# A change to a kernel

A Trainium2 kernel in raw Bass. Each change is traced through the code before it is run; then its result is given, and at the end why.

## The inputs

The reference program's inputs, by name, type and shape:

~~~text
x: float32 [16, 256, 256]
ctx_1024: float32 [16, 77, 256]
L0_xattn_Wq: float32 [256, 256]
L0_xattn_bq: float32 [256]
L0_xattn_Wkv: float32 [256, 512]
L0_xattn_bkv: float32 [512]
L0_xattn_Wp: float32 [256, 256]
L0_xattn_bp: float32 [256]
L0_ffn_ln_g: float32 [256]
L0_ffn_ln_b: float32 [256]
L0_ffn_router_w: float32 [256, 8]
L0_ffn_eg: float32 [8, 256]
L0_ffn_eb: float32 [8, 256]
L0_ffn_W1: float32 [8, 256, 1024]
L0_ffn_b1: float32 [8, 1024]
L0_ffn_W2: float32 [8, 256, 1024]
L0_ffn_b2: float32 [8, 1024]
L0_ffn_Wo: float32 [8, 1024, 256]
L0_ffn_bo: float32 [8, 256]
~~~

## The kernel

This version passes the check below. Parts that the changes do not touch are left out, as marked.

~~~python
from contextlib import ExitStack
import numpy as np
import concourse.bass as bass
from concourse import mybir
from concourse.alu_op_type import AluOpType as ALU
F32 = mybir.dt.float32
F32R = mybir.dt.float32r
BF16 = mybir.dt.bfloat16
I32 = mybir.dt.int32
U32 = mybir.dt.uint32
ACTF = mybir.ActivationFunctionType
AXX = mybir.AxisListType.X
P = 128
BATCH, SEQ, D = 16, 256, 256
CTX = 77
HEADS, HD = 16, 16
EXPERTS, HIDDEN = 8, 1024
EPS = 1e-5
CLIP_OUT = 10000.0
CLIP_GATE = 20.0
TOKENS = BATCH * SEQ
NT = TOKENS // P
PAIRS = NT // 2
DC = D // P
HC = HIDDEN // P
HPC = HEADS // DC
HPB = HPC // 2
HALF = HPB * HD
KEYS = HEADS * CTX
KB = -(-KEYS // P)
TAIL = KEYS - (KB - 1) * P
BLOCK_HEADS = 3
VW = HD + 1
WIDTH = 512
ROW_HALF = 256
Z_TOKEN, Z_G1, Z_G2, Z_FIRST, ZW = D, D + 1, D + 2, D + 3, D + 4
CAP = TOKENS + ROW_HALF
ROWS = TOKENS + ROW_HALF
EARLY_TILES = 20
N_EARLY = -(-(2 * P * EARLY_TILES - EXPERTS * (WIDTH - 1)) // WIDTH)
N_FULL = (2 * TOKENS // ROW_HALF - EXPERTS) // 2
MIN_HALF = 2 * TOKENS // ROW_HALF - 2 * N_FULL
MAX_HALF = (2 * TOKENS + EXPERTS * (ROW_HALF - 1)) // ROW_HALF - 2 * N_FULL
N_LATE = N_FULL - N_EARLY
TYPES = "F" * N_EARLY + "FH" * MIN_HALF + "F" * (N_LATE - MIN_HALF) + "H" * (MAX_HALF - MIN_HALF)
MAX_TILES = len(TYPES)
MIN_TILES = N_FULL + MIN_HALF
LAG = 4
HR = 4
UNITS = [8 if t == "F" else 4 for t in TYPES]
SUBS = [4 if t == "F" else 2 for t in TYPES]
XBANKS = [2 if t == "F" else 1 for t in TYPES]
def starts(counts):
    return [sum(counts[:j]) for j in range(len(counts) + 1)]
UNIT0, SUB0, XBANK0 = starts(UNITS), starts(SUBS), starts(XBANKS)
YBANK0 = XBANK0
UNIT_OF = [(j, u) for j in range(MAX_TILES) for u in range(UNITS[j])]
SPLIT_AT = {"FF": {1: [(0, 2, 0)], 2: [(0, 2, 1)], 3: [(1, 1, 0)], 4: [(1, 1, 1)], 5: [(1, 0, 0)],
# ... lines 59 to 68 stand in the diff
    pieces = SPLIT_AT[(TYPES[j:] + "H")[0:2]].get(u, [])
    if TYPES[j - 1:j + 1] == "FH":
        pieces = [piece for piece in pieces if piece[0:2] != (0, 2)]
    return [(j + d, w, c) for d, w, c in pieces if j + d < MAX_TILES and (more or d == 0)]
def split_order(tiles):
    order = [(0, w, c) for pieces in FIRST_PIECES.values() for w, c in pieces]
    for j, u in UNIT_OF[0:UNIT0[tiles]]:
        order += splits(j, u, j + 1 < tiles)
    return {piece: k for k, piece in enumerate(order)}
PIECE = {tiles: split_order(tiles) for tiles in range(MIN_TILES, MAX_TILES + 1)}
def pieces_done(j, w, c=1, more=True):
    return PIECE[MAX_TILES if more else j + 1][j, w, c] + 1
NTHR_E, NTHR_H, NTHR_P = 2 * P * EARLY_TILES // WIDTH, TOKENS // ROW_HALF, TOKENS // WIDTH
C_IDENT = 0
C_TRI = C_IDENT + P
C_IOTA = C_TRI + P
C_VMASK = C_IOTA + P
C_TOKEN = C_VMASK + KB * BLOCK_HEADS
C_THR_E = C_TOKEN + NT
C_THR_H = C_THR_E + NTHR_E
C_THR_P = C_THR_H + NTHR_H
C_BASE = C_THR_P + NTHR_P
C_OFF = C_BASE + EXPERTS
C_ADD = C_OFF + 2 * EXPERTS
C_SIGN = C_ADD + 3
C_END = C_SIGN + 6
X_G, X_B, X_B1, X_B2, X_E = 0, DC, 2 * DC, 2 * DC + HC, 2 * DC + 2 * HC
X_END = X_E + 1
def block_heads(i):
    first = i * P // CTX
    last = min(i * P + P - 1, KEYS - 1) // CTX
    return first, last - first + 1
def constants():
    c = np.zeros((P, C_END), np.float32)
    p = np.arange(P)
    c[:, C_IDENT:C_IDENT + P] = np.eye(P)
    c[:, C_TRI:C_TRI + P] = p[:, None] < p[None, :]
    c[:, C_IOTA:C_IOTA + P] = p[None, :]
    for i in range(KB):
        first, n = block_heads(i)
        for j in range(BLOCK_HEADS):
# ... lines 110 to 125 left out
PR, ZR = 4, 4
# ... lines 127 to 130 left out
LATE_GATES = PAIRS - 3
SCORES_OF_BATCH = 8
def misc_turns():
    order = []
    for i in range(FIRST_ROUND, LAST_ROUND + 1):
# ... lines 136 to 142 left out
        uses += [("place", i // 2 - 4)] if even and 0 <= i // 2 - 4 < PAIRS else []
# ... lines 144 to 149 left out
    for i, u in order:
        side = 1 if i >= OVERLAP + LAG else 1 - side
# ... lines 152 to 154 left out
def build(nc, a, out):
    with ExitStack() as ctx:
        scope = [ctx]
        def sb(name, shape, dt=F32):
            return scope[-1].enter_context(nc.sbuf_tensor(name, shape, dt))
# ... lines 160 to 169 left out
        f_x1, f_put = sems("f_x1_", 3), sems("f_put", ZR)
        f_dump, f_pad, f_scatter = sem("f_dump"), sem("f_pad"), sem("f_scatter")
# ... lines 172 to 200 left out
        (w_high, w_low, rows_t_mm, rows_scaled, rows_high, rows_low, gate_mm, up_mm, down_mm,
         gate_out, gate_clipped, silu_made, hid_made, hid_clipped, hid_high, hid_low, y_added,
         y_clipped, y_scaled, first_found, part_gates, gate_known, token_kept) = (
            sem(n) for n in ("w_high", "w_low", "rows_t_mm", "rows_scaled", "rows_high",
                             "rows_low", "gate_mm", "up_mm", "down_mm", "gate_out",
                             "gate_clipped", "silu_made", "hid_made", "hid_clipped", "hid_high",
                             "hid_low", "y_added", "y_clipped", "y_scaled", "first_found",
# ... lines 208 to 265 left out
        q_h = [sb(f"q_h{i}", [P, DC, SEQ], F32R) for i in range(2)]
        q_l = [sb(f"q_l{i}", [P, DC, SEQ], F32R) for i in range(2)]
        v_blocks = [sb(f"v_blocks{i}", [P, KB, BLOCK_HEADS, VW]) for i in range(2)]
        probs = [sb(f"probs{i}", [P, HEADS, CTX]) for i in range(2)]
        probs_t = [sb(f"probs_t{i}", [P, KB, P]) for i in range(2)]
        zeros = sb("zeros", [P, D])
        qk_bias = sb("qk_bias", [P, 2 * DC])
        bq_scaled = sb("bq_scaled", [P, DC])
        maxes = [sb(f"maxes{i}", [P, HEADS]) for i in range(2)]
        wp = sb("wp", [P, DC, D])
        rows = sb("rows", [P, 4, D])
        bv_row, bp_row, g_row, b_row = (rows[:, i, :] for i in range(4))
        xs = [sb(f"xs{i}", [P, D]) for i in range(XR)]
        attn = [sb(f"attn{i}", [P, D]) for i in range(2)]
        attn_t = [sb(f"attn_t{i}", [P, DC, P]) for i in range(2)]
        recip = [sb(f"recip{i}", [P, HEADS]) for i in range(2)]
        x1 = [sb(f"x1_{i}", [P, D]) for i in range(3)]
        y = [sb(f"y{i}", [P, D]) for i in range(2)]
        router = sb("router", [P, DC, EXPERTS])
        xf = [sb(f"xf{i}", [P, D]) for i in range(XFR)]
        xf_t = [sb(f"xf_t{i}", [P, DC, P]) for i in range(2)]
        z = [sb(f"z{i}", [P, 2, ZW]) for i in range(ZR)]
        stats = sb("stats", [P, 3, MV, 6])
        mv = sb("mv", [P, MV, 3, 2])
        root = sb("root", [P, 3])
        scale = sb("scale", [P, MV, 2, 3])
        shift = sb("shift", [P, MV, 3])
        logits = [sb(f"logits{i}", [P, EXPERTS]) for i in range(2)]
        best = sb("best", [P, NT, 8])
        best_idx = [sb(f"best_idx{i}", [P, 2, 8], U32) for i in range(2)]
        pick = [sb(f"pick{i}", [P, 2, 2]) for i in range(2)]
        chosen = [sb(f"chosen{i}", [P, 2, 2, EXPERTS]) for i in range(2)]
        place = sb("place", [P, 2, 2, EXPERTS])
        gates = sb("gates", [P, NT])
        gate_sum = sb("gate_sum", [P, NT])
        scope.pop().close()
        gate_in = [sb(f"gate_in{i}", [P, WIDTH]) for i in range(3)]
        hid = [sb(f"hid{i}", [P, WIDTH]) for i in range(2)]
        hh = [sb(f"hh{i}", [P, WIDTH], F32R) for i in range(HR)]
        hl = [sb(f"hl{i}", [P, WIDTH], F32R) for i in range(HR)]
        xh[1] = sb("xh1", [P, DC, WIDTH], F32R)
# ... lines 307 to 313 stand in the diff
        misc, (last_on_bank6, last_on_bank7) = misc_turns()
        misc_read = {"ctx": lambda b: (ctx_t_out, b + 1), "attn": lambda i: (attn_t_out, i + 1),
                     "q": lambda b: (q_out, 2 * b + 2), "proj": lambda i: (x1_made, i + 1),
                     "xn": lambda i: (xn_t_out, i + 1), "logits": lambda i: (logits_out, i + 1),
                     "k": lambda b: (k_out, 2 * b + 2), "v": lambda b: (v_added, b + 1),
                     "xf": lambda i: (xf_t_out, i + 1), "rows": lambda c: (rows_scaled, c + 1),
                     "place": lambda p: (place_read, p + 1)}
        def misc_of(name, i):
            return misc_bank[misc[name, i][0]]
        def row_bank(j, c):
            if j == 0:
                return misc_of("rows", c)
            return banks[2] if j == 1 or c == 0 else banks[7]
        def rstd_of(kind, i):
            r = i + {0: -5, 1: 2, 2: 4}[kind]
            return r, r % MV
        def puts(s, upto):
            return 64 * ((upto - s + ZR - 1) // ZR)
        def tiles_from(e, tile, count, body, ending):
            if tile + 1 == MAX_TILES:
                body(tile, False)
                ending(tile + 1)
            elif tile + 1 < MIN_TILES:
                body(tile, True)
                tiles_from(e, tile + 1, count, body, ending)
            else:
                with e.If(count > tile + 1):
                    body(tile, True)
                    tiles_from(e, tile + 1, count, body, ending)
                with e.Else():
                    body(tile, False)
                    ending(tile + 1)
        def sync_program(e):
            def load_x(i):
                if i >= XR:
                    e.wait_ge(x1_made, i - XR + 1)
                e.dma_start(xs[i % XR][:, :], a["x"][i * P:(i + 1) * P, :]).then_inc(f_x[i % XR], 16)
            def load_ctx(b):
                if b >= 2:
                    e.wait_ge(ctx_t_mm, b - 1)
                e.dma_start(cs[b % 2][:, :], a["ctx"][b * CTX:(b + 1) * CTX, :]).then_inc(
                    f_ctx[b % 2], 16)
            def load_weights(fl, dst, n):
                e.dma_start(dst[:, :, :], a[n].rearrange("(c p) n -> p c n", p=P)).then_inc(fl, 16)
# ... lines 358 to 384 left out
            def load_row(fl, k, n):
                e.dma_start(rows[:, k, :], a[n].broadcast_to([P, D])).then_inc(fl, 16)
# ... lines 387 to 438 left out
            def load_matrix(j, w):
                if j:
                    e.wait_ge(w_low, pieces_done(j - 1, w))
                src = src_of[w][bass.ds(expert[j], 1)]
                if w == 2:
                    e.dma_start(raw[w][:, :, :].rearrange("p a (m n) -> p a m n", n=D),
                                src.rearrange("e p a m n -> (e p) a m n")).then_inc(f_raw[w], 16)
                else:
                    e.dma_start(raw[w][:, :, :], src.rearrange("e p c n -> (e p) c n")).then_inc(
                        f_raw[w], 16)
            def load_rows(j):
# ... lines 450 to 453 left out
                n = SUBS[j]
                e.dma_start(zg[j % 2][:, 0:n, :], z_rows[bass.ds(row[j], n * P), :].rearrange(
                    "(s p) d -> p s d", p=P)).then_inc(f_zg[j % 2], 16)
            def wait_puts(upto):
                for s, fl in enumerate(f_put):
                    e.wait_ge(fl, puts(s, upto))
            for i in range(FIRST_ROUND, OVERLAP + 2):
                nb = i // 2 + 1
                batch = 0 <= nb < BATCH
                if i == EARLY_TILES + 8:
                    e.wait_ge(early_known, 1)
                    load_expert(0)
                    load_matrix(0, 1)
                if 8 <= i + 7 < NT:
                    load_x(i + 7)
                load_rest(i)
                if batch and i % 2:
                    load_values(nb)
                    if nb + 2 < BATCH:
                        load_ctx(nb + 2)
                if i == EARLY_TILES + 9:
                    load_matrix(0, 0)
                    wait_puts(EARLY_TILES // 2)
                    load_rows(0)
                if i == EARLY_TILES + 10:
                    load_matrix(0, 2)
                    e.wait_ge(q_mm, BATCH)
                    e.wait_ge(v_mm, BATCH)
                    load_expert(1)
                    load_rows(1)
                if 0 <= i - 2 < NT:
                    store_x1(i - 2)
                if batch and i % 2 == 0:
                    if nb == 0:
                        spread_keys(nb)
                    store_values(nb)
                    if nb:
                        spread_keys(nb)
            load_matrix(1, 1)
            load_matrix(1, 0)
            def write_pads():
                e.wait_ge(pads_known, 1)
# ... lines 496 to 502 stand in the diff
                    e.wait_ge(full_known, 1)
                load_expert(j)
                if j == 3:
# ... lines 506 to 512 stand in the diff
                load_matrix(tiles - 1, 2)
                for fl in f_raw:
                    e.wait_ge(fl, 16 * tiles)
                for s, fl in enumerate(f_par):
                    e.wait_ge(fl, 32 * ((tiles - s + PR - 1) // PR))
                for s, fl in enumerate(f_zg):
                    e.wait_ge(fl, 16 * ((tiles - s + 1) // 2))
            for j in range(2, 4):
                tile(j)
            e.wait_ge(half_known, 1)
            count = e.value_load(tile_count[0:1, 0:1], min_val=MIN_TILES, max_val=MAX_TILES)
            tiles_from(e, 4, count, tile, ending)
        def pool_program(e):
            steps, kept = [0], [0]
            def stepped(instruction):
                steps[0] += 1
                instruction.then_inc(rstd_step, 1)
                e.wait_ge(rstd_step, steps[0])
            def make_xf(i):
                e.wait_ge(y_made, i + 1)
                if i == 0:
                    e.wait_ge(f_rows, 32)
                if i >= XFR:
                    e.wait_ge(xf_t_mm, i - XFR + 1)
                    e.wait_ge(z_made, i - XFR + 1)
                e.tensor_tensor(xf[i % XFR][:, :], y[i % 2][:, :], g_row, ALU.mult).then_inc(
                    xf_part, 1)
                e.wait_ge(xf_part, i + 1)
                e.tensor_tensor(xf[i % XFR][:, :], xf[i % XFR][:, :], b_row, ALU.add).then_inc(
                    xf_made, 1)
            def roots(r):
                q = r % MV
                if 0 <= r + 5 < NT:
                    e.wait_ge(x_var, r + 6)
                if 0 <= r - 2 < NT:
                    e.wait_ge(x1_var, r - 1)
                if 0 <= r - 4 < NT:
                    e.wait_ge(xf_var, r - 3)
                stepped(e.tensor_tensor(root[:, :], mv[:, q, :, 1], const[:, C_ADD:C_ADD + 3],
                                        ALU.add))
                stepped(e.tensor_tensor(root[:, :], root[:, :], half[:, :], ALU.pow))
# ... lines 554 to 583 left out
            def put_rows(p):
# ... lines 585 to 588 left out
                for t in range(2):
                    for k in range(2):
                        e.indirect_dma_start(
                            out=z_rows, out_offset=bass.IndirectOffsetOnAxis(
                                ap=slot[:, 2 * p + t, k:k + 1], axis=0),
                            in_=z[p % ZR][:, t, :], in_offset=None,
                            bounds_check=EXPERTS * CAP - 1, oob_is_err=True).then_inc(
                                f_put[p % ZR], 16)
# ... lines 597 to 600 left out
            for i in range(2):
                e.memset(v_sb[i][:, :, HD:VW], 1.0).then_inc(ones_ready, 1)
            e.memset(mv[:, :, :, :], 1.0).then_inc(mv_ready, 1)
            e.wait_ge(half_ready, 1)
            e.wait_ge(mv_ready, 1)
            e.wait_ge(f_const, 32)
            def keep(j):
                n, info = SUBS[j], zg[j % 2]
                e.wait_ge(f_zg[j % 2], 16 * (j // 2 + 1))
                e.wait_ge(f_par[j % PR], 32 * (j // PR + 1))
                if j >= 4:
                    e.wait_ge(f_scatter, 16 * SUB0[j - 3])
                    e.wait_ge(y_scaled, SUB0[j - 3])
                e.tensor_copy(token[j % 4][:, 0:n], info[:, 0:n, Z_TOKEN].bitcast(I32)).then_inc(
                    token_kept, 1)
                if j:
                    e.wait_ge(gate_known, j)
                e.tensor_scalar(is_first[:, 0, 0:n], info[:, 0:n, Z_FIRST],
                                par[j % PR][:, X_E:X_E + 1], None, ALU.is_equal).then_inc(
                                    first_found, 1)
                e.tensor_scalar(is_first[:, 1, 0:n], info[:, 0:n, Z_FIRST],
                                par[j % PR][:, X_E:X_E + 1], 1.0, ALU.is_equal,
                                ALU.subtract).then_inc(first_found, 1)
                e.wait_ge(first_found, 2 * j + 2)
                for k, col in enumerate((Z_G1, Z_G2)):
                    e.tensor_tensor(is_first[:, k, 0:n], is_first[:, k, 0:n], info[:, 0:n, col],
                                    ALU.mult).then_inc(part_gates, 1)
                e.wait_ge(part_gates, 2 * j + 2)
                e.tensor_tensor(gate[j % 4][:, 0:n], is_first[:, 0, 0:n], is_first[:, 1, 0:n],
                                ALU.subtract).then_inc(gate_known, 1)
            def scatter(j):
                if j == 0:
                    e.wait_ge(f_dump, 16 * (ROW_HALF // P))
                    for s, fl in enumerate(f_x1):
                        e.wait_ge(fl, 16 * ((NT - s + 2) // 3))
                e.wait_ge(token_kept, j + 1)
                for s in range(SUBS[j]):
                    e.wait_ge(y_scaled, SUB0[j] + s + 1)
                    if j and s == 0:
                        e.wait_ge(f_scatter, 16 * SUB0[j])
# ... lines 641 to 647 stand in the diff
                    make_xf(i - 3)
                if i % 2 and 0 <= i // 2 + 1 < BATCH:
                    spread_values(i // 2 + 1)
                if i <= NT + 3:
                    roots(i)
                if 0 <= i < NT:
                    add_bp(i)
                p = i // 2 - 5
                if i % 2 == 0 and 0 <= p < LATE_GATES - 1:
                    put_rows(p)
                if i == NT + 4:
                    put_rows(LATE_GATES - 1)
                    keep(0)
            for p in range(LATE_GATES, PAIRS):
                put_rows(p)
            def tile(j, more=True):
                if more:
                    keep(j + 1)
                if j:
                    scatter(j - 1)
            def ending(tiles):
                scatter(tiles - 1)
                e.wait_ge(f_scatter, 16 * SUB0[tiles])
            for j in range(2):
                tile(j)
            e.wait_ge(half_known, 1)
            count = e.value_load(tile_count[0:1, 0:1], min_val=MIN_TILES, max_val=MAX_TILES)
            tiles_from(e, 2, count, tile, ending)
        def act_program(e):
            def ctx_t(b):
                e.wait_ge(ctx_t_mm, b + 1)
                if b:
                    e.wait_ge(v_mm, b)
                e.activation(c_t[:, :, :], misc_of("ctx", b)[:, 0:DC * CTX].rearrange(
                    "p (c k) -> p c k", c=DC), ACTF.Copy).then_inc(ctx_t_out, 1)
            def keys(b):
                ps = misc_of("k", b)
                e.wait_ge(k_mm, b + 1)
                if b:
                    e.wait_ge(k_low, b)
# ... lines 688 to 690 left out
                for m in range(DC):
                    e.activation(k_t[:, m, :], ps[:, m * CTX:(m + 1) * CTX], ACTF.Identity,
                                 bias=qk_bias[:, DC + m:DC + m + 1]).then_inc(k_out, 1)
                e.wait_ge(k_out, 2 * b + 2)
                e.activation(k_parts[:, 0, :, :], k_t[:, :, :], ACTF.Copy).then_inc(k_high, 1)
            def xn_t_copy(i):
# ... lines 697 to 700 left out
                e.activation(xn_t[b % 2][:, :, s * P:(s + 1) * P],
                             misc_of("xn", i)[:, 0:DC * P].rearrange("p (c k) -> p c k", c=DC),
                             ACTF.Copy).then_inc(xn_t_out, 1)
            def queries(b):
# ... lines 705 to 710 left out
                for m in range(DC):
                    e.activation(q_t[:, m, :], ps[:, m * SEQ:(m + 1) * SEQ], ACTF.Identity,
# ... lines 713 to 716 left out
                e.activation(q_h[b % 2][:, :, :], q_t[:, :, :], ACTF.Copy).then_inc(q_high, 1)
            def exp_scores(i, m):
                e.wait_ge(less_max, 4 * i + 2 * m + 2)
                part = probs[i % 2][:, m * HPC:(m + 1) * HPC, :]
                e.activation(part, part, ACTF.Exp).then_inc(exp_made, 1)
            def probs_t_copy(i, g):
# ... lines 723 to 727 left out
                if g < 2:
                    e.activation(probs_t[i % 2][:, k0:k0 + 4, :],
                                 ps[:, :].rearrange("p (j k) -> p j k", k=P),
                                 ACTF.Copy).then_inc(probs_t_out, 1)
                else:
                    e.activation(probs_t[i % 2][:, k0, :], ps[:, 0:P], ACTF.Copy)
                    e.activation(probs_t[i % 2][0:TAIL, k0 + 1, :], ps[0:TAIL, P:2 * P],
                                 ACTF.Copy).then_inc(probs_t_out, 1)
            def attn_t_copy(i):
# ... lines 737 to 739 left out
                e.activation(attn_t[i % 2][:, :, :],
                             misc_of("attn", i)[:, 0:DC * P].rearrange("p (c k) -> p c k", c=DC),
                             ACTF.Copy).then_inc(attn_t_out, 1)
            def xf_t_copy(i):
# ... lines 744 to 746 left out
                e.activation(xf_t[i % 2][:, :, :],
                             misc_of("xf", i)[:, 0:DC * P].rearrange("p (c k) -> p c k", c=DC),
                             ACTF.Copy).then_inc(xf_t_out, 1)
            def logits_copy(i):
# ... lines 751 to 753 left out
                e.activation(logits[i % 2][:, :], misc_of("logits", i)[:, 0:EXPERTS],
                             ACTF.Copy).then_inc(logits_out, 1)
            def make_xn(i):
# ... lines 757 to 760 left out
                e.activation(xn[i % 2][:, :], xs[i % XR][:, :], ACTF.Identity,
                             bias=shift[:, q, 0:1], scale=scale[:, q, 0, 0:1]).then_inc(xn_made, 1)
            def make_y(i):
# ... lines 764 to 767 left out
                e.activation(y[i % 2][:, :], x1[i % 3][:, :], ACTF.Identity,
                             bias=shift[:, q, 1:2], scale=scale[:, q, 0, 1:2]).then_inc(y_made, 1)
            def make_z(i):
# ... lines 771 to 773 left out
                if p >= ZR and t == 0:
                    e.wait_ge(f_put[p % ZR], puts(p % ZR, p - ZR + 1))
                e.activation(z[p % ZR][:, t, 0:D], xf[i % XFR][:, :], ACTF.Identity,
                             bias=shift[:, q, 2:3], scale=scale[:, q, 0, 2:3]).then_inc(z_made, 1)
            def mark(p):
                e.wait_ge(picked, p + 1)
                if p >= ZR:
                    e.wait_ge(f_put[p % ZR], puts(p % ZR, p - ZR + 1))
                e.activation(z[p % ZR][:, :, Z_TOKEN].bitcast(I32),
                             const[:, C_TOKEN + 2 * p:C_TOKEN + 2 * p + 2], ACTF.Copy).then_inc(
                                 marked, 1)
                e.activation(z[p % ZR][:, :, Z_FIRST], pick[p % 2][:, :, 0], ACTF.Copy).then_inc(
                    marked, 1)
            def gate_exp(p0, p1):
                e.wait_ge(gap_made, p1)
                part = gates[:, 2 * p0:2 * p1]
                e.activation(part, part, ACTF.Exp).then_inc(gap_exp, 1)
            def high_weights(j, w, c):
                if c == 0:
                    e.wait_ge(f_raw[w], 16 * (j + 1))
                    if j == 1 and w == 1:
                        e.wait_ge(xf_made, NT)
                        for s, fl in enumerate(f_x1):
                            e.wait_ge(fl, 16 * ((NT - s + 2) // 3))
                    if j >= 2:
                        e.wait_ge(down_mm if w == 2 else up_mm, UNIT0[j - 1])
                e.activation(wh[j % 2][:, w, c, :], raw[w][:, c, :], ACTF.Copy).then_inc(w_high, 1)
            def scale_rows(j, cols):
                n = SUBS[j] * P
                for c in cols:
# ... lines 804 to 809 left out
                    if c == 0:
                        e.wait_ge(f_par[j % PR], 32 * (j // PR + 1))
                        if j:
                            e.wait_ge(rows_low, j)
                    e.activation(xa[:, c, 0:n], src, ACTF.Identity,
                                 scale=par[j % PR][:, X_G + c:X_G + c + 1],
                                 bias=par[j % PR][:, X_B + c:X_B + c + 1]).then_inc(rows_scaled, 1)
            def high_rows(j):
                n = SUBS[j] * P
                e.wait_ge(rows_scaled, 2 * j + 2)
                if j == 1:
                    e.wait_ge(values_mm, NT)
                if j >= 2:
                    e.wait_ge(up_mm, UNIT0[j - 1])
                e.activation(xh[j % 2][:, :, 0:n], xa[:, :, 0:n], ACTF.Copy).then_inc(rows_high, 1)
            def gate_to_sbuf(n):
                j, u = UNIT_OF[n]
                ps, dst = gate_bank[n % 2], gate_in[n % 3]
                e.wait_ge(gate_mm, n + 1)
                if n >= 3:
                    e.wait_ge(hid_made, n - 2)
                if TYPES[j] == "F":
                    e.activation(dst[:, :], ps[:, 0:WIDTH], ACTF.Identity,
                                 bias=par[j % PR][:, X_B2 + u:X_B2 + u + 1]).then_inc(gate_out, 1)
                else:
                    m = X_B2 + 2 * u
                    e.activation(dst[:, 0:ROW_HALF], ps[:, 0:ROW_HALF], ACTF.Identity,
                                 bias=par[j % PR][:, m:m + 1])
                    e.activation(dst[:, ROW_HALF:WIDTH], ps[:, ROW_HALF:WIDTH], ACTF.Identity,
                                 bias=par[j % PR][:, m + 1:m + 2]).then_inc(gate_out, 1)
            def silu_gate(n):
                e.wait_ge(gate_clipped, n + 1)
                e.activation(gate_in[n % 3][:, :], gate_in[n % 3][:, :], ACTF.Silu).then_inc(
                    silu_made, 1)
            def high_hidden(n):
                e.wait_ge(hid_clipped, n + 1)
                if n >= HR:
                    e.wait_ge(down_mm, n - HR + 1)
                e.activation(hh[n % HR][:, :], hid[n % 2][:, :], ACTF.Copy).then_inc(hid_high, 1)
            def scale_out(j):
# ... lines 850 to 856 stand in the diff
                batch = 0 <= nb < BATCH
                before = 0 <= i - 1 < NT
                if before:
                    probs_t_copy(i - 1, 0)
                if 0 <= i - 2 < NT:
                    attn_t_copy(i - 2)
                if before:
                    probs_t_copy(i - 1, 1)
                if 0 <= i - 3 < NT:
                    make_y(i - 3)
                if batch and even:
                    keys(nb)
                if 0 <= i < NT:
                    exp_scores(i, 0)
                if batch and not even:
                    queries(nb)
                if before:
                    probs_t_copy(i - 1, 2)
                if 0 <= i - 5 < NT:
                    logits_copy(i - 5)
                    make_z(i - 5)
                if 0 <= i < NT:
                    exp_scores(i, 1)
                if 0 <= nb + 1 < BATCH and not even:
                    ctx_t(nb + 1)
                if 0 <= i + 3 < NT:
                    xn_t_copy(i + 3)
                if 0 <= i - 4 < NT:
                    xf_t_copy(i - 4)
                if 0 <= i + 4 < NT:
                    make_xn(i + 4)
                p = i // 2 - 4
                if even and 0 <= p < PAIRS:
                    mark(p)
                    if p < LATE_GATES:
                        gate_exp(p, p + 1)
                    elif p == PAIRS - 1:
                        gate_exp(LATE_GATES, PAIRS)
                        e.activation(silu_loaded[:, :], half[:, 0:1], ACTF.Silu)
            for i in range(FIRST_ROUND, OVERLAP):
                round_ops(i)
                if i == NT - 2:
                    scale_rows(0, (0, 1))
                    high_rows(0)
                for w, c in FIRST_PIECES.get(i, []):
                    high_weights(0, w, c)
            def late(n, last):
                if 0 <= n - 2 < last:
                    high_hidden(n - 2)
                if 0 <= n - 1 < last:
                    silu_gate(n - 1)
            def tile(j, more=True):
                _, at_scale, at_high, _ = rows_at(j)
                for u in range(UNITS[j]):
                    n = UNIT0[j] + u
                    late(n, UNIT0[j + 1])
                    gate_to_sbuf(n)
                    if more and u == at_high:
# ... lines 915 to 922 stand in the diff
                        if u == at_scale + 1:
                            scale_rows(1, (1,))
                    elif more and u == at_scale:
                        scale_rows(j + 1, (0, 1))
                    if j == 0:
                        round_ops(OVERLAP + u)
# ... lines 929 to 934 stand in the diff
            e.wait_ge(half_known, 1)
            count = e.value_load(tile_count[0:1, 0:1], min_val=MIN_TILES, max_val=MAX_TILES)
            tiles_from(e, 2, count, tile, ending)
        def dve_program(e):
            steps = [0]
            def stepped(instruction):
                steps[0] += 1
                instruction.then_inc(table_step, 1)
                e.wait_ge(table_step, steps[0])
            def softmax_input(i, m):
                if m == 0 and i >= 2:
                    e.wait_ge(probs_t_mm, 3 * (i - 1))
                u0 = 4 * i + 2 * m
                for g in range(2):
                    u = u0 + g
                    hs = slice(m * HPC + g * HPB, m * HPC + (g + 1) * HPB)
                    view = score_bank[u % 3][:, 0:HPB * CTX].rearrange("p (h k) -> p h k", h=HPB)
                    e.wait_ge(scores_mm, u + 1)
                    e.tensor_reduce(maxes[i % 2][:, hs], view, AXX, ALU.max).then_inc(max_found, 1)
                for g in range(2):
                    u = u0 + g
                    hs = slice(m * HPC + g * HPB, m * HPC + (g + 1) * HPB)
                    view = score_bank[u % 3][:, 0:HPB * CTX].rearrange("p (h k) -> p h k", h=HPB)
                    e.wait_ge(max_found, u + 1)
                    e.tensor_tensor(probs[i % 2][:, hs, :], view,
                                    maxes[i % 2][:, hs].unsqueeze(2).broadcast_to([P, HPB, CTX]),
                                    ALU.subtract).then_inc(less_max, 1)
            def low_keys(b):
                e.wait_ge(k_high, b + 1)
                e.tensor_tensor(k_parts[:, 1, :, :], k_t[:, :, :], k_parts[:, 0, :, :].bitcast(F32),
                                ALU.subtract).then_inc(k_low, 1)
            def mv_free(r):
                if r - MV >= FIRST_ROUND:
                    e.wait_ge(rstd_made, r - MV + 6)
            def xf_sums(i):
                e.wait_ge(xf_made, i + 1)
                e.bn_stats(stats[:, 2, i % MV, :], xf[i % XFR][:, :]).then_inc(xf_summed, 1)
            def xf_variance(i):
                r, q = rstd_of(2, i)
                e.wait_ge(xf_summed, i + 1)
# ... lines 975 to 1058 left out
            def find_slots(p):
# ... lines 1060 to 1064 left out
                if p == PAIRS - 1:
# ... lines 1066 to 1077 left out
            def gate_norm(p0, p1):
                e.wait_ge(gap_exp, min(p0, LATE_GATES) + 1)
                for p in range(p0, p1):
                    if p >= ZR:
                        e.wait_ge(f_put[p % ZR], puts(p % ZR, p - ZR + 1))
# ... lines 1083 to 1180 left out
            def round_ops(i):
# ... lines 1182 to 1192 left out
                if not even and 0 <= p < PAIRS:
                    if p < LATE_GATES:
                        gate_norm(p, p + 1)
                    elif p == PAIRS - 1:
                        gate_norm(LATE_GATES, PAIRS)
# ... lines 1198 to 1211 left out
                if even and 0 <= i // 2 - 4 < PAIRS:
# ... lines 1213 to 1230 left out
                if not even and 0 <= p < PAIRS:
# ... lines 1232 to 1236 left out
                if j == 1 and w == 1 and c == 0:
                    e.wait_ge(values_mm, NT)
                e.tensor_tensor(wl[j % 2][:, w, c, :], raw[w][:, c, :],
                                wh[j % 2][:, w, c, :].bitcast(F32), ALU.subtract).then_inc(w_low, 1)
            def low_rows(j):
                n = SUBS[j] * P
                e.wait_ge(rows_high, j + 1)
                e.tensor_tensor(xl[j % 2][:, :, 0:n], xa[:, :, 0:n],
                                xh[j % 2][:, :, 0:n].bitcast(F32), ALU.subtract).then_inc(
                                    rows_low, 1)
            def clip_gate(n):
                e.wait_ge(gate_out, n + 1)
                e.tensor_scalar(gate_in[n % 3][:, :], gate_in[n % 3][:, :], CLIP_GATE, -CLIP_GATE,
                                ALU.min, ALU.max).then_inc(gate_clipped, 1)
            def gated(n):
                j, u = UNIT_OF[n]
                h, g, ps = hid[n % 2], gate_in[n % 3], up_bank[n % 2]
                e.wait_ge(silu_made, n + 1)
                e.wait_ge(up_mm, n + 1)
                if n >= 2:
                    e.wait_ge(hid_high, n - 1)
                if TYPES[j] == "F":
                    e.scalar_tensor_tensor(
                        h[:, :], ps[:, 0:WIDTH], par[j % PR][:, X_B1 + u:X_B1 + u + 1], g[:, :],
                        ALU.add, ALU.mult).then_inc(hid_made, 1)
                else:
                    m = X_B1 + 2 * u
                    e.scalar_tensor_tensor(
                        h[:, 0:ROW_HALF], ps[:, 0:ROW_HALF], par[j % PR][:, m:m + 1],
                        g[:, 0:ROW_HALF], ALU.add, ALU.mult)
                    e.scalar_tensor_tensor(
                        h[:, ROW_HALF:WIDTH], ps[:, ROW_HALF:WIDTH], par[j % PR][:, m + 1:m + 2],
                        g[:, ROW_HALF:WIDTH], ALU.add, ALU.mult).then_inc(hid_made, 1)
                e.wait_ge(hid_made, n + 1)
                e.tensor_scalar(h[:, :], h[:, :], CLIP_OUT, -CLIP_OUT, ALU.min, ALU.max).then_inc(
                    hid_clipped, 1)
            def low_hidden(n):
                e.wait_ge(hid_high, n + 1)
                e.tensor_tensor(hl[n % HR][:, :], hid[n % 2][:, :], hh[n % HR][:, :].bitcast(F32),
                                ALU.subtract).then_inc(hid_low, 1)
# ... lines 1277 to 1293 stand in the diff
                if 0 <= n - 2 < last:
                    low_hidden(n - 2)
                if 0 <= n - 1 < last:
                    gated(n - 1)
            def tile(j, more=True):
                at_low = rows_at(j)[3]
                for u in range(UNITS[j]):
                    n = UNIT0[j] + u
                    if u:
                        for piece in splits(j, u - 1, more):
                            low_weights(*piece, more)
                    elif j:
                        for piece in splits(j - 1, UNITS[j - 1] - 1):
                            low_weights(*piece)
                    if more and u == at_low:
                        low_rows(j + 1)
                    late(n, UNIT0[j + 1])
# ... lines 1311 to 1316 stand in the diff
                            count_halves()
                    if j == 1 and u == 0:
                        full_table()
                    if j == 1 and u == 2:
                        half_table()
# ... lines 1322 to 1328 stand in the diff
            tiles_from(e, 2, count, tile, ending)
        def pe_program(e):
            def claim(name, i):
                bank, before = misc[name, i]
                if before:
                    e.wait_ge(*misc_read[before[0]](before[1]))
                return misc_bank[bank]
            def scores(i, m):
                b, s = divmod(i, 2)
                if s == 0 and m == 0:
                    e.wait_ge(q_low, b + 1)
                    e.wait_ge(f_kblocks[b % 2], 16 * HPC * (b // 2 + 1))
                u0 = 4 * i + 2 * m
                if u0 >= 2:
                    e.wait_ge(less_max, u0 - 1)
                for k, (qs, w) in enumerate(((q_h, 0), (q_l, 0), (q_h, 1))):
                    for g in range(2):
                        mm = e.matmul(
                            score_bank[(u0 + g) % 3][:, 0:HPB * CTX],
                            qs[b % 2][g * HALF:(g + 1) * HALF, m, s * P:(s + 1) * P],
                            k_blocks[b % 2][g * HALF:(g + 1) * HALF, w, m, :, :].rearrange(
                                "p h k -> p (h k)"), start=(k == 0), stop=(k == 2))
                        if k == 2:
                            mm.then_inc(scores_mm, 1)
            def transpose_probs(i, g):
                v = 3 * i + g
                ps = trans_bank[v % 2]
                flat = probs[i % 2][:, :, :].rearrange("p h k -> p (h k)")
                if g == 0:
                    e.wait_ge(exp_made, 2 * i + 2)
                if v >= 2:
                    e.wait_ge(probs_t_out, v - 1)
                for j, k in enumerate(range(4 * g, min(4 * g + 4, KB))):
                    size = P if k < KB - 1 else TAIL
                    mm = e.transpose(ps[0:size, j * P:(j + 1) * P], flat[:, k * P:k * P + size],
                                     ident)
                mm.then_inc(probs_t_mm, 1)
            def transpose_ctx(b):
                ps = claim("ctx", b)
                e.wait_ge(f_ctx[b % 2], 16 * (b // 2 + 1))
                for c in range(DC):
# ... lines 1370 to 1479 left out
            def round_second(i):
# ... lines 1481 to 1488 left out
                if i % 2 == 0 and 0 <= i // 2 - 4 < PAIRS:
# ... lines 1490 to 1501 left out
            def transpose_rows(j, cols):
                e.wait_ge(f_zg[j % 2], 16 * (j // 2 + 1))
                for c in cols:
# ... lines 1505 to 1509 left out
                    else:
                        e.wait_ge(place_read, PAIRS)
                        e.wait_ge(rows_scaled, 2 * j)
                    for s in range(SUBS[j]):
                        at = (s if TYPES[j] == "F" else c * SUBS[j] + s) * P
# ... lines 1515 to 1519 left out
            def up(n, w, ps, free, done):
# ... lines 1521 to 1531 left out
                for h in range(WIDTH // cols):
                    m = u if TYPES[j] == "F" else 2 * u + h
                    for c in range(DC):
                        for k, (ws, xx) in enumerate(((wh, xh), (wh, xl), (wl, xh))):
# ... lines 1536 to 1541 left out
            def up_gate(n):
                up(n, 1, gate_bank[n % 2], gate_out, gate_mm)
            def up_value(n):
                up(n, 0, up_bank[n % 2], hid_made, up_mm)
            def down(n, more=True):
# ... lines 1547 to 1557 left out
                for h in range(chunks):
                    m = chunks * u + h
                    for s in range(SUBS[j]):
                        at = (h * SUBS[j] + s) * P
                        for k, (hs, ws) in enumerate(((hh, wh), (hh, wl), (hl, wh))):
# ... lines 1563 to 1575 left out
            for n in range(UNITS[0]):
# ... lines 1577 to 1580 left out
                if n >= LAG:
                    down(n - LAG)
# ... lines 1583 to 1586 left out
            def tile(j, more=True):
                for u in range(UNITS[j]):
                    n = UNIT0[j] + u
                    up_gate(n)
                    up_value(n)
                    down(n - LAG, more or u < LAG)
                    if u == rows_at(j)[0] and more:
                        transpose_rows(j + 1, (0, 1))
            def ending(tiles):
                for n in range(UNIT0[tiles], UNIT0[tiles] + LAG):
                    down(n - LAG, False)
# ... lines 1598 to 1607 left out
def kernel(**inputs):
# ... lines 1609 to 1650 left out
    out = nc.dram_tensor("out_rows", [ROWS, D], F32, kind="ExternalOutput").ap()
# ... lines 1652 to 1654 left out
~~~

## The check

Each version is built for the chip and then run in the instruction-level simulator with its race detector on. The run must end, and the outputs must be finite and agree with the reference within bounds. A version can fail by a data race, a semaphore race, a deadlock, NaN or inf, wrong values, a read of memory that it has not written, or a refusal by the build. The simulator fills memory that was never written with NaN and refuses most reads of bytes that still belong to an earlier tile.

## Change 1, to the kernel above

~~~diff
--- before.py
+++ after.py
@@ -59,10 +59,14 @@
                    6: [(1, 0, 1)]},
             "FH": {1: [(0, 2, 0)], 2: [(0, 2, 1)], 3: [(1, 1, 0)], 4: [(1, 1, 1)], 5: [(1, 0, 0)],
                    6: [(1, 0, 1), (1, 2, 0)], 7: [(1, 2, 1)]},
-            "HF": {0: [(1, 1, 0)], 1: [(1, 1, 1)], 2: [(1, 0, 0), (1, 0, 1)]},
+            "HF": {0: [(1, 1, 0), (1, 1, 1)], 1: [(1, 0, 0)], 2: [(1, 0, 1)]},
             "HH": {0: [(1, 1, 0), (1, 1, 1)], 1: [(0, 2, 0), (1, 0, 0)], 2: [(1, 0, 1), (0, 2, 1)]}}
 FIRST_PIECES = {EARLY_TILES + 8: [(1, 0)], EARLY_TILES + 9: [(1, 1)],
                 EARLY_TILES + 10: [(0, 0), (0, 1)]}
+def outputs_after(j, u):
+    if u == LAG and j:
+        return j - 1
+    return j - 2 if u == 0 and j >= 2 and UNITS[j - 1] == LAG else None
 def rows_at(j):
     return (3, 4, 6, 7) if j == 0 else {"F": (3, 4, 5, 6), "H": (0, 1, 2, 3)}[TYPES[j]]
 def splits(j, u, more=True):
@@ -307,7 +311,7 @@
         xl[1] = sb("xl1", [P, DC, WIDTH], F32R)
         wl[1] = sb("wl1", [P, 3, 2, HIDDEN], F32R)
         wh[1] = sb("wh1", [P, 3, 2, HIDDEN], F32R)
-        yo = sb("yo", [P, 4, D])
+        yo = [sb(f"yo{i}", [P, 4, D]) for i in range(2)]
         score_bank, trans_bank, value_bank, misc_bank = (
             banks[0:3], banks[3:5], banks[5], banks[6:8])
         gate_bank, up_bank, down_bank = (banks[0], banks[3]), (banks[1], banks[4]), banks[5:7]
@@ -496,7 +500,10 @@
                 for x in range(EXPERTS):
                     first = e.value_load(pad_at[0:1, x:x + 1], min_val=0,
                                          max_val=EXPERTS * CAP - ROW_HALF)
+                    e.wait_ge(gate_mm, UNIT0[1] + x)
                     e.dma_start(z_rows[bass.ds(first, ROW_HALF), :], a["pad"]).then_inc(f_pad, 16)
+                    if x == EXPERTS // 2:
+                        load_matrix(2, 2)
             def tile(j, more=True):
                 if j == 3:
                     write_pads()
@@ -506,7 +513,8 @@
                     wait_puts(PAIRS)
                     e.wait_ge(f_pad, 16 * EXPERTS)
                 load_rows(j)
-                load_matrix(j - 1, 2)
+                if j != 3:
+                    load_matrix(j - 1, 2)
                 load_matrix(j, 1)
                 load_matrix(j, 0)
             def ending(tiles):
@@ -641,7 +649,7 @@
                     e.indirect_dma_start(
                         out=out, out_offset=bass.IndirectOffsetOnAxis(
                             ap=token[j % 4][:, s:s + 1], axis=0),
-                        in_=yo[:, s, :], in_offset=None, bounds_check=ROWS - 1,
+                        in_=yo[j % 2][:, s, :], in_offset=None, bounds_check=ROWS - 1,
                         oob_is_err=True, compute_op=ALU.add).then_inc(f_scatter, 16)
             for i in range(FIRST_ROUND, LAST_ROUND + 1):
                 if 0 <= i - 3 < NT:
@@ -850,7 +858,7 @@
                 e.wait_ge(y_clipped, j + 1)
                 e.wait_ge(gate_known, j + 1)
                 for s in range(SUBS[j]):
-                    e.activation(yo[:, s, :], yo[:, s, :], ACTF.Copy,
+                    e.activation(yo[j % 2][:, s, :], yo[j % 2][:, s, :], ACTF.Copy,
                                  scale=gate[j % 4][:, s:s + 1]).then_inc(y_scaled, 1)
             def round_ops(i):
                 even, nb = i % 2 == 0, i // 2 + 1
@@ -915,8 +923,8 @@
                         high_rows(j + 1)
                     for piece in splits(j, u, more):
                         high_weights(*piece)
-                    if u == LAG - 1 and j:
-                        scale_out(j - 1)
+                    if outputs_after(j, u) is not None:
+                        scale_out(outputs_after(j, u))
                     if more and j == 0:
                         if u == at_scale:
                             scale_rows(1, (0,))
@@ -929,6 +937,8 @@
             def ending(tiles):
                 for n in range(UNIT0[tiles], UNIT0[tiles] + LAG):
                     late(n, UNIT0[tiles])
+                    if n == UNIT0[tiles] and UNITS[tiles - 1] == LAG:
+                        scale_out(tiles - 2)
                 scale_out(tiles - 1)
             for j in range(2):
                 tile(j)
@@ -1277,17 +1287,22 @@
             def finish_tile(j):
                 n = SUBS[j]
                 e.wait_ge(down_mm, UNIT0[j + 1])
-                if j:
-                    e.wait_ge(f_scatter, 16 * SUB0[j])
+                if j == 1:
+                    for s, fl in enumerate(f_put):
+                        e.wait_ge(fl, puts(s, PAIRS))
+                if j >= 2:
+                    e.wait_ge(f_scatter, 16 * SUB0[j - 1])
                 for s in range(n // 2):
                     e.tensor_tensor(
-                        yo[:, 2 * s:2 * s + 2, :],
+                        yo[j % 2][:, 2 * s:2 * s + 2, :],
                         down_bank[s][:, :].rearrange("p (s d) -> p s d", d=D),
                         bo_row[j % PR][:, :].unsqueeze(1).broadcast_to([P, 2, D]),
                         ALU.add).then_inc(y_added, 1)
+            def clip_out(j):
+                y_j = yo[j % 2][:, 0:SUBS[j], :]
                 e.wait_ge(y_added, YBANK0[j + 1])
-                e.tensor_scalar(yo[:, 0:n, :], yo[:, 0:n, :], CLIP_OUT, -CLIP_OUT, ALU.min,
-                                ALU.max).then_inc(y_clipped, 1)
+                e.tensor_scalar(y_j, y_j, CLIP_OUT, -CLIP_OUT, ALU.min, ALU.max).then_inc(
+                    y_clipped, 1)
             for i in range(FIRST_ROUND, OVERLAP):
                 round_ops(i)
             def late(n, last):
@@ -1311,6 +1326,8 @@
                     clip_gate(n)
                     if u == LAG - 1 and j:
                         finish_tile(j - 1)
+                    if outputs_after(j, u) is not None:
+                        clip_out(outputs_after(j, u))
                     if j == 0:
                         round_ops(OVERLAP + u)
                         if u == UNITS[0] - 1:
@@ -1322,7 +1339,10 @@
             def ending(tiles):
                 for n in range(UNIT0[tiles], UNIT0[tiles] + LAG):
                     late(n, UNIT0[tiles])
+                    if n == UNIT0[tiles] and UNITS[tiles - 1] == LAG:
+                        clip_out(tiles - 2)
                 finish_tile(tiles - 1)
+                clip_out(tiles - 1)
             for j in range(2):
                 tile(j)
             count = e.value_load(tile_count[0:1, 0:1], min_val=MIN_TILES, max_val=MAX_TILES)
~~~

### Trace

1. The hunks in order.
 - "HF" of `SPLIT_AT`: the same four pieces, spread differently over u = 0, 1, 2. New host function `outputs_after`.
 - `yo` becomes two buffers of [P, 4, D], 4096 bytes per partition each.
 - `write_pads`: a `gate_mm` wait before each pad, and `load_matrix(2, 2)` inside at x = 4. Sync `tile`: no `load_matrix(j - 1, 2)` at j = 3.
 - Pool `scatter` and ACT `scale_out` use `yo[j % 2]`. ACT calls `scale_out` by `outputs_after`, once more in `ending`.
 - DVE `finish_tile`: new waits (`f_put` at j = 1, `f_scatter` at `SUB0[j - 1]` from j = 2). The clip moves to `clip_out`, called by `outputs_after` and in `ending`.

2. Constants. N_EARLY = ceil(1032 / 512) = 3, N_FULL = 12, MIN_HALF = 8, MAX_HALF = 39 - 24 = 15, N_LATE = 9. TYPES is FFF, then FH eight times (tiles 3 to 18), F (19), H (20 to 26). MIN_TILES = 20, MAX_TILES = 27. F has 8 units and 4 subs, H has 4 and 2.

3. "HF". Does `PIECE` numbering move away from what the waits assume? `split_order` walks u upward, and the order before and after is (1,1,0), (1,1,1), (1,0,0), (1,0,1). The numbers are identical. ACT issues `high_weights(*piece)` from `splits(j, u, more)` and DVE issues `low_weights` from `splits(j, u - 1, more)`, so both follow the table.

4. Can the earlier (1,1,1) or (1,0,0) stall? Take H tile 4 and F tile 5. At u = 0 ACT waits `f_raw[1]` at 96, from `load_matrix(5, 1)`, which needs the tile 4 w = 1 pieces split during tile 3. Sync first issues `load_matrix(4, 2)`, which needs `pieces_done(3, 2)`, split at tile 3 u = 1, 2. The `up_mm` wait is `UNIT0[4]`, all of tile 3, and it sits at c = 0 ahead of both writes. The last piece is high at u = 2 and low at u = 3, before tile 5. Nothing circular appears.

5. Is every tile clipped and scaled exactly once, in order? Tile 1: u = 4 gives 0. Tile 2: u = 4 gives 1. Tile 4 (H) never reaches u = 4, so tile 3 is taken at tile 5 u = 0, because UNITS[4] = 4 and 5 - 2 = 3. Then tile 5 u = 4 gives 4. Tile 20 (H) leaves 19 for tile 21 u = 0, which is 21 - 2. With count 20 the last tile is F: 18 goes at tile 19 u = 4, and `ending` does 19. With count 21 to 27 the last is H: `ending` does tiles - 2 at its first unit, then tiles - 1. Tile 0 yields None at u = 4 and u = 0. ACT and DVE use the same function, so the counts of `y_clipped` and `y_scaled` fit.

6. Does `y_added` mean the right tile in `clip_out(j)`? It waits `YBANK0[j + 1]`. `finish_tile(j - 1)` runs at u = 3, before the u = 4 clip. For H tiles `finish_tile(3)` is at tile 4 u = 3 and its clip at tile 5 u = 0, before `finish_tile(4)` at tile 5 u = 3. The wait also closes DVE's own read after write, which the Trainium skill's VectorE page says needs a semaphore.

7. Reuse of `yo`. `finish_tile(2)` writes yo[0] after `f_scatter` reaches 16 * SUB0[1] = 64, the four scatters of tile 0. Could tile 1's increments meet that early? Pool's `scatter(1)` first waits `e.wait_ge(f_scatter, 16 * SUB0[j])`, which is 64, so no later increment exists below 64. Middle trip: `finish_tile(5)` waits 16 * SUB0[4] = 256, tiles 0 to 3, and tile 4's scatter starts only at 256. The Trainium skill's DMA page warns of two DMAs sharing one semaphore; waiting only at whole-tile totals, each gating the next tile, avoids that. The same gate keeps accumulating scatters of different tiles apart.

8. Does that wait deadlock? `finish_tile(j)` is at tile j + 1 u = 3. It needs `scale_out(j - 2)`, placed at tile j - 1 u = 4 or tile j u = 0, both earlier on ACT. Pool in tile(4) does `keep(5)` and then holds in `scatter(3)` until ACT's tile 5 u = 0. ACT gets there with rows 5, whose `keep(3)`-side release is already past. `keep(6)` comes after that scatter and asks for `SUB0[3]`, tiles 0 to 2, already finished. `gate[j % 4]` is still guarded by `e.wait_ge(y_scaled, SUB0[j - 3])`.

9. Can ACT and DVE block each other within a unit? At tile 5 u = 0 ACT runs `late`, `gate_to_sbuf(n)`, weights, then `scale_out(3)`. DVE runs `low_weights` for the previous unit, `late(n)`, `clip_gate(n)`, then `clip_out(3)`. DVE needs only what ACT issued before its `scale_out`: `hid_high`, `silu_made`, `gate_out`. At u = 4 it is the same. In `ending` DVE's `late(n)` needs ACT's `late(n)`, which comes first.

10. What lay under yo1? From `gate_in` on, the second scope sums to 6144 + 4096 + 8192 + 8192 + 4096 + 4096 + 24576 + 24576 = 83968 bytes, so yo0 spans 83968 to 88064 and yo1 to 92160, relative to the scope's start. yo0 keeps its place. The first scope's beginning, XR, XFR and MV stand in lines left out, so the exact neighbours of yo1 cannot be named.

11. Does `f_put` cover them? `puts(s, 16)` is 64 * 4 = 256 on each of four semaphores, exactly the sixteen pairs at 4 DMAs of 16. Those DMAs are the last readers of `z`; `z`'s writers, `xf`, `stats`, `logits`, `chosen`, `place` and `gates` feed them. If yo1 met `x1` instead, its store DMAs are waited on through `f_x1` in `high_weights(1, 1, 0)`, and DVE's `low_weights` follows that by the subtract's dependence. Pool issues all `put_rows` before its `tile(0)`, so the wait ends.

12. Space: growth is at most 4096 bytes and vanishes if the old scope reached further; the total cannot be formed.

13. `write_pads`. Pads wait `gate_mm` at 8 to 15, so PE must reach n = 14 without anything sync issues later. Before the pads, tile(2) has issued expert 2, rows 2, matrices (1,2), (2,1) and (2,0). `transpose_rows(2)` at n = 11 and the tile 1 splits at u = 3 to 6 use just these. `down(8)` at n = 12 needs w = 2 of tile 1 and the down banks' release by `finish_tile(0)` at n = 11, which has no scatter wait.

14. `load_matrix(2, 2)` at x = 4 waits `pieces_done(1, 2)`, split at u = 1, 2 and low by n = 11. `expert[2]` was set by `load_expert(2)`. It is needed at tile 2 u = 1, n = 17. The skipped call at j = 3 is exactly this one, so `f_raw[2]` still counts 16 per tile. PE needs rows 3 at tile 2 u = 3 (n = 19), after the pads at n = 14, and their load still waits `f_pad` at 128.

15. Operands: `y_j` is a slice of [P, n, D] in SBUF, in place as before; `finish_tile` still takes one PSUM input. All `yo` uses are renamed in the printed lines.

16. Forecast: no fault follows from the printed lines. The riskiest access is `finish_tile(1)`'s first write of yo1 over old-scope bytes, closed by `e.wait_ge(fl, puts(s, PAIRS))`. What remains open is the hidden layout and hidden waits. A pass is expected.

Verdict before the run: it passes the check (chance of passing: 85 in 100).

### Result

The version passed the check. It also gave the right result on a Trainium2 chip.

## Why change 1 passed

A near version failed with a data race:

~~~text
RaceCondition: Single-core race (core 0)
WRITE(yo1) without proper synchronization with prior op READ(z0) that updates f_put0 to 224, but this WRITE only waited on f_put0 >= 192. The prior op is SDMA packets on SWDGE queue 0 (qPoolDynamic) engines 0,1,2,3,4,5,6,7,8,9,10,11,12,13,14,15 (#49 on engine 0).
Prior Instruction I-3372 :  PL DMACopy out=[dt.float32@z_rows_set:[[260, 34816], [1, 260]]] in=[dt.float32@z0_set:[[520, 128], [1, 260]], dt.int32@slot_set+49:[[64, 128], [1, 1]], R[Pool_val_34815_3370]] queue=qPoolDynamic mode=Copy oob_is_err=True cce_op=AluOpType.bypass single_packet=False ant_dge_precooked=False  update:S[f_put0]+=16
[cut]
~~~

From that version to this one:

~~~diff
--- before.py
+++ after.py
@@ -1288,4 +1288,7 @@
                 n = SUBS[j]
                 e.wait_ge(down_mm, UNIT0[j + 1])
+                if j == 1:
+                    for s, fl in enumerate(f_put):
+                        e.wait_ge(fl, puts(s, PAIRS))
                 if j >= 2:
                     e.wait_ge(f_scatter, 16 * SUB0[j - 1])
~~~

The riskiest access is `finish_tile(1)`'s first write of the new `yo1`. Its bytes fell to the scope closed by `scope.pop().close()`, and the message shows that they include bytes of `z0`. `put_rows` DMAs read `z0` until pair 12, the last with p % ZR = 0.

Each pair adds 4 × 16 = 64 to its semaphore, so `f_put0` ends at 256. Without the guard, the detector credits DVE with only `f_put0 >= 192`. That matches `gate_norm` at p = 12: `puts(0, 9)` = 64 × 3. The racing read raises the count to 224, the second DMA of pair 12; `slot_set+49` also gives t = 0, k = 1 there. DVE's write of `yo1` was thus unordered with a read of `z0`.

The added `e.wait_ge(fl, puts(s, PAIRS))` waits 256 on all four semaphores, so every `z` reader has finished. The message supplies the rule: the write must be synchronized with the prior read, here by a wait for the final count, 256, of the semaphore that the read updates. The Trainium skill's DMA page adds that only the full increment shows that a DMA has finished. Pool issues every `put_rows` before its `tile(0)`, so the wait ends. Later `yo` reuse is kept by `e.wait_ge(f_scatter, 16 * SUB0[j - 1])`.

The trace in hindsight. The forecast was right. Step 11 decided it: it recounted `puts(s, 16)` as 256 on each semaphore and named those DMAs as the last readers of `z`. The other numbers recount too: 20 and 27 tiles, 83968 bytes, and scatter totals 64 and 256.

Step 10 could not place `yo1`; the near version's message settles that it meets `z0`. Step 11's alternative, `x1`, rested on an ordering in `low_weights` whose first lines are left out. Steps 8 and 13 leaned on hidden waits for the `zg` loads and the down banks, and step 12 on an unformed space total; the pass shows that none of these failed in this run.

To carry over. When a change adds a buffer in a scope that reuses freed SBUF, find the last DMA readers of the old tensors and check that the new buffer's first writer is ordered after them, as here by a wait for their final semaphore count, not only for the count of an earlier reuse.
